# A change to a kernel

A Trainium2 kernel in Tile for eight cores. Each change is traced through the code before it is run; then its result is given, and at the end why.

## The inputs

From the reference program:

~~~python
kernel_name = 'mk_decoder_postln_d1_seqx_r4_e13aba'
~~~

The reference program's inputs, by name, type and shape, before any split over the cores:

~~~text
x: bfloat16 [32, 112, 256]
ctx_1024: bfloat16 [32, 375, 256]
L0_attn_Wq: bfloat16 [256, 256]
L0_attn_bq: bfloat16 [256]
L0_attn_Wk: bfloat16 [256, 256]
L0_attn_bk: bfloat16 [256]
L0_attn_Wv: bfloat16 [256, 256]
L0_attn_bv: bfloat16 [256]
L0_attn_Wo: bfloat16 [256, 256]
L0_attn_bo: bfloat16 [256]
L0_xattn_Wq: bfloat16 [256, 256]
L0_xattn_bq: bfloat16 [256]
L0_xattn_Wk: bfloat16 [256, 256]
L0_xattn_bk: bfloat16 [256]
L0_xattn_Wv: bfloat16 [256, 256]
L0_xattn_bv: bfloat16 [256]
L0_xattn_Wo: bfloat16 [256, 256]
L0_xattn_bo: bfloat16 [256]
L0_ffn_w_gate: bfloat16 [768, 256]
L0_ffn_w_up: bfloat16 [768, 256]
L0_ffn_w_down: bfloat16 [256, 768]
~~~

## The kernel

This version passes the check below. Parts that the changes do not touch are left out, as marked.

~~~python
import numpy as np
import ml_dtypes
from concourse import mybir
import concourse.bass as bass
F32 = mybir.dt.float32
BF = mybir.dt.bfloat16
I16 = mybir.dt.int16
AF = mybir.ActivationFunctionType
OP = mybir.AluOpType
AX = mybir.AxisListType
GROUPS = [list(range(8))]
ALL8 = ("core_a", "core_b", "hbm")
NB, L, S, D, H, DI = 4, 112, 375, 256, 16, 768
ST = 3
SP = S // ST
# ... lines 16 to 22 left out
        "L0_ffn_w_down": (None, ALL8),
    }
def _consts():
    slopes = (np.float32(1.0) / np.float32(2.0) ** (np.arange(H, dtype=np.float32) / np.float32(H))).astype(np.float32)
    kb = np.zeros((128, 4, L), np.float32)
    rel = (np.arange(L) - (L - 1)).astype(np.float64)
    for m in range(4):
        for g in range(4):
            rest = 4.0 * slopes[m * 4 + g].astype(np.float64) * rel
            for t in range(3):
                part = rest.astype(np.float32).astype(ml_dtypes.bfloat16).astype(np.float64)
                kb[32 * g + 16 + t, m] = part.astype(np.float32)
                rest = rest - part
    par = (np.arange(128) // 16) % 2
    mask = np.stack([par == 0, par == 1], 1).astype(np.float32)
    onesd = np.zeros((128, 3, 16), np.float32)
    onesd[:, 0] = 1.0
    onesd[:, 2] = 1.0
    ident = np.eye(128, dtype=np.float32)
    ia = np.zeros((128, L), np.float32)
    ia[:L] = np.eye(L)
    ia[L] = 1.0
# ... lines 45 to 51 stand in the diff
    g = lambda n: ins[n][tuple(slice(None) for _ in ins[n].shape)]
    c1_np, c2_np = _consts()
    c1_d = nc.inline_tensor(c1_np, name="c1_tab")
    c2_d = nc.inline_tensor(c2_np, name="c2_tab")
    w_loc = nc.dram_tensor("ffn_gu_loc", [128, 384], BF)
    w_all = nc.dram_tensor("ffn_gu_all", [8, 128, 384], BF)
    d_loc = nc.dram_tensor("ffn_d_loc", [96, 256], BF)
    d_all = nc.dram_tensor("ffn_d_all", [8, 96, 256], BF)
    from contextlib import ExitStack
# ... lines 61 to 67 stand in the diff
        U32 = mybir.dt.uint32
        junk = ap.tile([128, 512], BF, name="junk")
        nc.vector.memset(junk[:].bitcast(U32), 0)
        wpad = ap.tile([128, 2, 2, H, 32], BF, name="wpad")
# ... lines 72 to 79 stand in the diff
        nc.gpsimd.memset(neghalf[:], -0.5)
        fw = ap.tile([128, 704], BF, name="fw")
        nc.gpsimd.memset(fw[:].bitcast(U32), 0)
        xs = cp.tile([L + 1, NB, D], BF, name="xs")
        nc.sync.dma_start(out=xs[:L], in_=g("x").rearrange("b p c -> p b c"))
        identb_t = cp.tile([128, 128], BF, name="identb")
        nc.scalar.dma_start(out=identb_t[:], in_=c1_d[:])
        identb = identb_t[:]
        def wload(eng, name):
            t = cp.tile([128, 2, D], BF, name="w_" + name)
            eng.dma_start(out=t[:], in_=g(name).rearrange("(k p) n -> p k n", p=128))
            return t
        wq_s = wload(nc.sync, "L0_attn_Wq")
        wk_s = wload(nc.scalar, "L0_attn_Wk")
        c2 = cp.tile([128, 48 + 4 * L + L + 2], BF, name="c2")
        nc.sync.dma_start(out=c2[:], in_=c2_d[:])
        onesd = c2[:, 0:48]
        kb = c2[:, 48:48 + 4 * L].rearrange("p (m j) -> p m j", m=4)
        ia = c2[:, 48 + 4 * L:48 + 5 * L]
        mask = c2[:, 48 + 5 * L:48 + 5 * L + 2]
        bqv = g("L0_attn_bq").rearrange("(m h d) -> h d m", m=4, h=4)
        for i in range(4):
            (nc.sync if i % 2 else nc.scalar).dma_start(out=bqp16[32 * i:32 * i + 16, :], in_=bqv[i])
        wv_s = wload(nc.scalar, "L0_attn_Wv")
        ctxs = ap.tile([SP, NB, ST, D], BF, name="ctxs")
        def ctx_load(b):
            nc.sync.dma_start(out=ctxs[:, b], in_=g("ctx_1024")[b].rearrange("(p t) c -> p t c", t=ST))
        ctx_load(0)
        wk_c = wload(nc.scalar, "L0_xattn_Wk")
        brow = cp.tile([128, 2, D], BF, name="brow")
        nc.gpsimd.dma_start(out=brow[:, 0], in_=g("L0_attn_bv").partition_broadcast(128))
        wv_c = wload(nc.scalar, "L0_xattn_Wv")
        ctx_load(1)
        bcol16 = cp.tile([128, 2], BF, name="bcol16")
        nc.gpsimd.dma_start(out=bcol16[:], in_=g("L0_xattn_bk").rearrange("(k p) -> p k", p=128))
        nc.gpsimd.dma_start(out=brow[:, 1], in_=g("L0_xattn_bv").partition_broadcast(128))
        nc.gpsimd.dma_start(out=xs[L:L + 1, :, :], in_=g("L0_attn_bo").unsqueeze(0).unsqueeze(0).to_broadcast([1, NB, D]))
        wo_s = wload(nc.sync, "L0_attn_Wo")
        wq_c = wload(nc.sync, "L0_xattn_Wq")
        ctx_load(2)
        wo_c = wload(nc.sync, "L0_xattn_Wo")
        ctx_load(3)
        x1 = cp.tile([L + 1, NB, D], BF, name="x1")
        nc.gpsimd.dma_start(out=x1[L:L + 1, :, :], in_=g("L0_xattn_bo").unsqueeze(0).unsqueeze(0).to_broadcast([1, NB, D]))
        nc.gpsimd.dma_start(out=fw[0:96, 0:256], in_=g("L0_ffn_w_gate"))
        nc.gpsimd.dma_start(out=fw[0:96, 256:512], in_=g("L0_ffn_w_up"))
        nc.gpsimd.dma_start(out=fw[:, 512:704].rearrange("p (k i) -> p k i", k=2), in_=g("L0_ffn_w_down").rearrange("(k p) i -> p k i", p=128))
        identf_t = cp.tile([128, 128], F32, name="identf")
        nc.gpsimd.tensor_copy(identf_t[:], identb)
        identf = identf_t[:]
        bqp = cp.tile([128, 4], F32, name="bqp")
        nc.vector.tensor_copy(bqp[:], bqp16[:])
        bcol = cp.tile([128, 2], F32, name="bcol")
        xT = ap.tile([128, 2, NB * L], BF, name="xT")
        ctxT = ap.tile([128, 2, NB, ST, SP], BF, name="ctxT")
        qT = ap.tile([128, 4, NB * L], BF, name="qT")
# ... lines 136 to 141 stand in the diff
        wg = cp.tile([128, 4, 8, 96], BF, name="wg")
        wd = cp.tile([128, 6, D], BF, name="wd")
        ps1 = ExitStack()
        pmm = ps1.enter_context(tc.tile_pool(name="pmm", bufs=4, space=bass.MemoryType.PSUM))
        psc = ps1.enter_context(tc.tile_pool(name="psc", bufs=2, space=bass.MemoryType.PSUM))
        def mm_tile(shape, dt=F32):
            return pmm.tile(shape, dt, name="mm", tag="mm")
# ... lines 149 to 202 stand in the diff
            ag = sm.tile([L, 2], F32, name="ag")
            nc.vector.bn_aggr(ag[:], st[:])
            ve = sm.tile([L, 1], F32, name="ve")
            nc.vector.tensor_scalar(ve[:], ag[:, 1:2], 1e-5, None, OP.add)
# ... lines 207 to 389 stand in the diff
        ones2 = cp.tile([2, 128], F32, name="ones2")
        nc.gpsimd.memset(ones2[:], 1.0 / QMAX)
        pf = es.enter_context(tc.tile_pool(name="pf", bufs=6, space=bass.MemoryType.PSUM, reuse_waits="tile"))
        pe = es.enter_context(tc.tile_pool(name="pe", bufs=2, space=bass.MemoryType.PSUM, reuse_waits="tile"))
        def gmax(mx, n, name, floor):
            P = mx.shape[0]
            tp = pe.tile([n, 128], F32, name="ex", tag="ex")
            nc.tensor.transpose(tp[:, :P], mx, identf[:P, :P])
            snd = cp.tile([n, 1], F32, name="snd_" + name)
            nc.vector.tensor_reduce(snd[:], tp[:, :P], AX.X, OP.max)
            rcv = cp.tile([n, 9], F32, name="rcv_" + name)
            if floor is None:
                nc.gpsimd.memset(rcv[:, 8:9], 1e-12 * QMAX)
            else:
                nc.vector.tensor_scalar(rcv[:, 8:9], floor[:n], 1e-12 * QMAX, None, OP.mult)
            with tc.collective(replica_groups=GROUPS, shared_outs=[rcv[:, 0:8]], sems=1) as cc:
                (rs_,) = cc.sems
                inc = cc.remote_dma_broadcast_einops(rcv[:, 0:8], snd[:], remote_sem=rs_, repeat="R p f -> S p (R f)")
                cc.wait_inc(rs_, inc, acquire=[rcv[:, 0:8]])
            sc = cp.tile([128, n], F32, name="s_" + name)
            if n == 1:
                bc = pe.tile([128, 9], F32, name="ex3", tag="ex")
                nc.tensor.matmul(bc[:], ones1[:], rcv[:], start=True, stop=True)
                nc.vector.tensor_reduce(sc[:], bc[:], AX.X, OP.max)
            else:
                dg = cp.tile([n, n, 9], F32, name="dg_" + name)
                nc.vector.tensor_tensor(dg[:], rcv[:].unsqueeze(1).to_broadcast([n, n, 9]), identf[:n, :n].unsqueeze(2).to_broadcast([n, n, 9]), OP.mult)
                bc = pe.tile([128, n, 9], F32, name="ex3", tag="ex")
                nc.tensor.matmul(bc[:].rearrange("p a r -> p (a r)"), ones2[:n], dg[:].rearrange("p a r -> p (a r)"), start=True, stop=True)
                nc.vector.tensor_reduce(sc[:], bc[:], AX.X, OP.max)
            inv = cp.tile([128, n], F32, name="i_" + name)
            nc.vector.reciprocal(inv[:], sc[:])
            return sc, inv
        N = NB * L
        mx1 = sm.tile([L, 1], F32, name="mx1")
        nc.vector.tensor_reduce(mx1[:], x2m[:], AX.X, OP.max)
        s1, i1_ = gmax(mx1[:], 1, "x", None)
        xqi = fp.tile([128, 2, N], I16, name="xqi")
        xqb = fp.tile([128, 2, N], BF, name="xqb")
        for k in range(2):
            nc.vector.tensor_scalar(xqi[:, k], x2T[:, k], i1_[:], None, OP.mult)
            nc.vector.tensor_scalar(xqb[:, k], xqi[:, k], s1[:], None, OP.mult)
        fj = fp.tile([128, 512], BF, name="fjunk")
        nc.gpsimd.memset(fj[:].bitcast(U32), 0)
        warm(7, fj, pf.tile([128, 512], F32, name="pt", tag="pt"))
        gu = [fp.tile([128, 6, N], BF, name="gate_b"), fp.tile([128, 6, N], BF, name="up_b")]
        m2 = fp.tile([128, 2, 6], F32, name="m2")
        for u in range(2):
            for j in range(6):
                pt = pf.tile([128, N], F32, name="pt", tag="pt")
                for k in range(2):
                    nc.tensor.matmul(pt[:], wg[:, 2 * k + u].rearrange("p r c -> p (r c)")[:, j * 128:(j + 1) * 128], xqb[:, k], start=k == 0, stop=k == 1)
                nc.scalar.copy(gu[u][:, j], pt[:])
                nc.vector.tensor_reduce(m2[:, u, j:j + 1], gu[u][:, j], AX.X, OP.max, apply_absolute_value=True)
        mx2 = sm.tile([128, 2], F32, name="mx2")
        nc.vector.tensor_reduce(mx2[:], m2[:], AX.X, OP.max)
        s2, i2_ = gmax(mx2[:], 2, "gu", None)
        gi = fp.tile([128, 6, N], I16, name="gi")
        ui = fp.tile([128, 6, N], I16, name="ui")
# ... lines 449 to 455 left out
        for j in range(0, 6, HB):
            nc.vector.tensor_scalar(fl(gi, j), fl(gu[0], j), i2_[:, 0:1], None, OP.mult)
            nc.scalar.activation(fl(sg, j), fl(gi, j), AF.Sigmoid, scale=s2[:, 0:1])
        for j in range(0, 6, HB):
            nc.vector.tensor_scalar(fl(ui, j), fl(gu[1], j), i2_[:, 1:2], None, OP.mult)
        t3 = fp.tile([128, 1], F32, name="t3")
        nc.vector.tensor_scalar(t3[:], s2[:, 0:1], 1.0 / 65536.0, None, OP.mult)
        t3r = fp.tile([128, 1], F32, name="t3r")
        nc.vector.reciprocal(t3r[:], t3[:])
        def absmax(src, j, dst, tag):
            n = HB * N
            a = fp.tile([128, n], I16, name="am_" + tag, tag="am", bufs=2)
            nc.vector.tensor_scalar(a[:], fl(src, j).bitcast(I16), 0x7FFF, None, OP.bitwise_and)
            v = a[:].bitcast(BF)
            lvl = 0
            while n > 224:
                n //= 2
                o_ = fp.tile([128, n], BF, name=f"am{lvl}_" + tag, tag=f"am{lvl}", bufs=2)
# ... lines 474 to 476 left out
            nc.vector.tensor_reduce(dst, v, AX.X, OP.max)
        for j in range(0, 6, HB):
            nc.vector.tensor_scalar(fl(si, j), fl(sg, j), 65536.0, 65535.0, OP.mult, OP.min)
            nc.vector.tensor_tensor(fl(g2, j), fl(si, j), fl(gi, j), OP.mult)
            absmax(g2, j, m3[:, j // HB:j // HB + 1], "g")
        mx3 = sm.tile([128, 1], F32, name="mx3")
        nc.vector.tensor_reduce(mx3[:], m3[:], AX.X, OP.max)
        s3, f3 = gmax(mx3[:], 1, "g2", t3r)
        g3 = fp.tile([128, 6, N], I16, name="g3")
# ... lines 486 to 497 left out
        s4u, f4 = gmax(mx4[:], 1, "o", t4r)
# ... lines 499 to 505 left out
        warm(7, fj, pf.tile([128, 512], F32, name="pt", tag="pt"))
        yb = fp.tile([L, NB, D], BF, name="yb")
        for b in range(NB):
            py = pf.tile([L, D], F32, name="py", tag="pt")
# ... lines 510 to 515 left out
        with tc.collective(replica_groups=GROUPS, shared_outs=[ya[:]], sems=1) as cc:
            (rs_,) = cc.sems
            inc = cc.remote_dma_broadcast_einops(ya[:], yb[:].rearrange("p b c -> p (b c)"), remote_sem=rs_, repeat="R p f -> S p R f")
            cc.wait_inc(rs_, inc, acquire=[ya[:]])
        ov = out.rearrange("(r b) p c -> p r b c", r=8)
        for r in range(8):
            eng = nc.sync if r % 2 == 0 else nc.scalar
            eng.dma_start(out=ov[:, r], in_=ya[:, r].rearrange("p (b c) -> p b c", b=NB))
~~~

## The check

Each version is built for the chip and then run in the instruction-level simulator with its race detector on. The run must end, and the outputs must be finite and agree with the reference within bounds. A version can fail by a data race, a semaphore race, a deadlock, NaN or inf, wrong values, a read of memory that it has not written, or a refusal by the build. The simulator fills memory that was never written with NaN and refuses most reads of bytes that still belong to an earlier tile. Tile gives a tile its slot at its first write; tiles of one tag take their slots in the order in which the code first writes them, while other ready work may be reordered; a deadlock over slots is found when the kernel is built.

## Change 1, to the kernel above

~~~diff
--- before.py
+++ after.py
@@ -45,7 +45,88 @@
     c1 = ident.astype(ml_dtypes.bfloat16)
     c2 = np.concatenate([onesd.reshape(128, 48), kb.reshape(128, 4 * L), ia, mask], 1).astype(ml_dtypes.bfloat16)
     return c1, c2
-ZPE = {(b, t) for b in range(4) for t in range(3) if t != 0}
+class Plan:
+    def __init__(self, slots):
+        self.tasks, self.slots = {}, slots
+    def add(self, name, eng, dur, fn, deps=(), alloc=None, uses=(), at=0, boost=0):
+        engs = eng if isinstance(eng, dict) else {eng: dur}
+        self.tasks[name] = dict(name=name, engs=engs, fn=fn, deps=list(deps), alloc=alloc, uses=list(uses), at=at, boost=boost)
+    def order(self):
+        T = self.tasks
+        owner = {t["alloc"][1]: n for n, t in T.items() if t["alloc"]}
+        users = {}
+        for n, t in T.items():
+            for u in t["uses"]:
+                t["deps"].append(owner[u])
+                users.setdefault(u, []).append(n)
+        succ = {n: [] for n in T}
+        for n, t in T.items():
+            for d in t["deps"]:
+                succ[d].append(n)
+        tail = {}
+        def path(n):
+            if n not in tail:
+                tail[n] = min(T[n]["engs"].values()) + max([150 + path(s) for s in succ[n]], default=0)
+            return tail[n]
+        for n in T:
+            path(n)
+        lat = lambda e: 200 if e == "PE" else 150
+        free, end, on, out = {}, {}, {}, []
+        slot_free = {p: [0] * k for p, k in self.slots.items()}
+        held = {}
+        left = {u: set(v) for u, v in users.items()}
+        todo = dict(T)
+        while todo:
+            best = None
+            for n, t in todo.items():
+                if any(d not in end for d in t["deps"]):
+                    continue
+                ready = max([t["at"]] + [end[d] + (0 if on[d] == "PE" and list(t["engs"]) == ["PE"] else lat(on[d])) for d in t["deps"]])
+                if t["alloc"]:
+                    sf = slot_free[t["alloc"][0]]
+                    if not sf:
+                        continue
+                    ready = max(ready, min(sf))
+                for e, d in t["engs"].items():
+                    st = max(ready, free.get(e, 0))
+                    key = (st - t["boost"] - min(400, 0), -tail[n])
+                    cand = (st, st + d, n, e)
+                    if best is None:
+                        best = (cand, tail[n] + t["boost"])
+                    else:
+                        (bs, be, bn, beng), bt = best
+                        if bn == n:
+                            if st + d < be:
+                                best = (cand, tail[n] + t["boost"])
+                        elif e == beng:
+                            hi, lo = (st, bs) if tail[n] + t["boost"] > bt else (bs, st)
+                            mine = tail[n] + t["boost"] > bt
+                            if (mine and st <= bs + 60) or (not mine and st + 60 < bs):
+                                best = (cand, tail[n] + t["boost"])
+                        elif st < bs:
+                            best = (cand, tail[n] + t["boost"])
+            assert best is not None, list(todo)
+            (st, en, n, e), _ = best
+            t = todo.pop(n)
+            free[e], end[n], on[n] = en, en, e
+            out.append((st, len(out), t, e))
+            if t["alloc"]:
+                p, tok = t["alloc"]
+                sf = slot_free[p]
+                sf.remove(min(sf))
+                held[tok] = p
+            for u in t["uses"]:
+                left[u].discard(n)
+                if not left[u]:
+                    slot_free[held[u]].append(max(end[x] for x in users[u]) + 180)
+        out.sort(key=lambda r: r[:2])
+        return out
+    def emit(self):
+        oo=self.order(); print('PLANEND',max(r[0] for r in oo)); tot={}
+        for r in oo: tot[r[3]]=tot.get(r[3],0)+r[2]['engs'][r[3]]; print('PL',int(r[0]),r[3],r[2]['name'],r[2]['engs'][r[3]])
+        print('TOT',tot)
+        for _, _, t, e in oo:
+            t["fn"](e)
 def kernel(tc, ins, outs):
     nc = tc.nc
     out = outs[0]
@@ -61,7 +142,7 @@
     with ExitStack() as es:
         cp = es.enter_context(tc.tile_pool(name="cp", bufs=1))
         wk = es.enter_context(tc.tile_pool(name="wk", bufs=2))
-        sm = es.enter_context(tc.tile_pool(name="sm", bufs=4))
+        sm = es.enter_context(tc.tile_pool(name="sm", bufs=8))
         as_ = ExitStack()
         ap = as_.enter_context(tc.tile_pool(name="ap", bufs=1))
         aw = as_.enter_context(tc.tile_pool(name="aw", bufs=2))
@@ -72,8 +153,8 @@
         nc.gpsimd.memset(wpad[:].rearrange("p a k h e -> p (a k h) e")[:, :, 16:32].bitcast(U32), 0)
         bqp16 = ap.tile([128, 4], BF, name="bqp16")
         nc.vector.memset(bqp16[:], 1.0)
-        vs = ap.tile([L, NB, 8, 3, 16], BF, name="vs")
-        nc.gpsimd.memset(vs[:].rearrange("p b a c d -> p (b a) c d")[:, :, 1].bitcast(U32), 0)
+        vs = ap.tile([L, NB, H, 17], BF, name="vs")
+        nc.gpsimd.memset(vs[:].rearrange("p b h d -> p (b h) d")[:, :, 16:17], 1.0)
         vcd = ap.tile([SP, NB, ST, 8, 3, 16], BF, name="vcd")
         nc.gpsimd.memset(vcd[:].rearrange("p b t a c d -> p (b t a) c d")[:, :, 1].bitcast(U32), 0)
         neghalf = cp.tile([128, 1], F32, name="neghalf")
@@ -136,6 +217,8 @@
         kT = ap.tile([128, 4, NB * L], BF, name="kT")
         kcT = ap.tile([128, 2, NB, ST, SP], BF, name="kcT")
         vc = ap.tile([SP, NB, ST, D], BF, name="vc")
+        rzs = ap.tile([L, NB, H], F32, name="rzs")
+        zc = ap.tile([SP, NB, ST, 2, 4, 2], F32, name="zc")
         x2 = cp.tile([L, NB, D], F32, name="x2")
         x2m = cp.tile([L, NB], F32, name="x2m")
         x2T = cp.tile([128, 2, NB * L], F32, name="x2T")
@@ -149,54 +232,277 @@
         def warm(n, src, pool_tile):
             for _ in range(n):
                 nc.tensor.matmul(pool_tile[:, :512], src[:, 0:128], src[:, 0:512], start=True, stop=True)
-        warm(5, junk, mm_tile([128, 512]))
+        PLAN = Plan({"mm": 4, "sc": 2})
+        add = PLAN.add
+        P_ = {}
+        W_ = {}
+        def mm(tok, shape, dt=F32):
+            P_[tok] = mm_tile(shape, dt)
+            return P_[tok]
+        def copy(e, dst, src_):
+            if e == "ACT":
+                nc.scalar.copy(dst, src_)
+            else:
+                nc.vector.tensor_copy(dst, src_)
+        mmul = nc.tensor.matmul
+        def t_warm(e):
+            warm(5, junk, mm("warm", [128, 512]))
+        add("warm", "PE", 2100, t_warm, alloc=("mm", "warm"))
+        add("warm_", "SP", 0, lambda e: None, uses=["warm"])
+        xsb, idb = xs, identb
         for k in range(2):
-            tp = mm_tile([128, NB * L], BF)
-            for b in range(NB):
-                nc.tensor.transpose(tp[:, b * L:(b + 1) * L], xs[:L, b, k * 128:(k + 1) * 128], identb[:L, :L])
-            if k == 0:
-                nc.vector.tensor_copy(xT[:, k], tp[:])
-            else:
-                nc.scalar.copy(xT[:, k], tp[:])
+            def f(e, k=k):
+                tp = mm(f"xt{k}", [128, NB * L], BF)
+                for b in range(NB):
+                    nc.tensor.transpose(tp[:, b * L:(b + 1) * L], xs[:L, b, k * 128:(k + 1) * 128], identb[:L, :L])
+            add(f"xt{k}", "PE", 500, f, alloc=("mm", f"xt{k}"), at=2400, deps=["warm"])
+            add(f"xT{k}", {"DVE": 300} if k == 0 else {"ACT": 424}, 0, lambda e, k=k: copy(e, xT[:, k], P_[f"xt{k}"][:]), uses=[f"xt{k}"], at=0 if k == 0 else 6600 - 424)
         for i, w in enumerate([wq_s, wk_s]):
-            nc.vector.tensor_copy(wpad[:, i, :, :, 0:16], w[:].rearrange("p k (h d) -> p k h d", h=H))
+            add(f"wpad{i}", "DVE", 202, lambda e, i=i, w=w: nc.vector.tensor_copy(wpad[:, i, :, :, 0:16], w[:].rearrange("p k (h d) -> p k h d", h=H)), at=3700)
+        add("bqp", "DVE", 70, lambda e: nc.vector.tensor_copy(bqp[:], bqp16[:]), at=6000)
+        add("bcol", "DVE", 70, lambda e: nc.vector.tensor_copy(bcol[:], bcol16[:]), at=6000)
         for m in range(4):
-            pq = mm_tile([128, NB * L])
+            for i, nm in enumerate("qk"):
+                def f(e, m=m, i=i, nm=nm):
+                    p = mm(f"p{nm}{m}", [128, NB, L])
+                    for k in range(2):
+                        mmul(p[:].rearrange("p b j -> p (b j)"), wpad[:, i, k].rearrange("p h e -> p (h e)")[:, m * 128:(m + 1) * 128], xT[:, k], start=k == 0, stop=k == 1)
+                add(f"p{nm}{m}", "PE", 380, f, deps=["xT0", "xT1", f"wpad{i}"], alloc=("mm", f"p{nm}{m}"))
+            add(f"qT{m}", "ACT", 518, lambda e, m=m: nc.scalar.activation(qT[:, m], P_[f"pq{m}"][:].rearrange("p b j -> p (b j)"), AF.Identity, bias=bqp[:, m:m + 1], scale=1.0), deps=["bqp"], uses=[f"pq{m}"])
+            add(f"kT{m}", "DVE", 535, lambda e, m=m: nc.vector.tensor_tensor(kT[:, m].rearrange("p (b j) -> p b j", b=NB), P_[f"pk{m}"][:], kb[:, m].unsqueeze(1).to_broadcast([128, NB, L]), OP.add), uses=[f"pk{m}"])
+        def vsl(t, h):
+            v = t.rearrange("p a c d -> p a (c d)")
+            return v[:, h // 2, 16 * (h % 2):16 * (h % 2) + 32]
+        sp16 = lambda a: a.rearrange("p (h d) -> p h d", h=H)
+        sp4 = lambda a: a.rearrange("p (a c d) -> p a c d", a=8, c=2)
+        def add_ln(pre, py_tok, b, dst, deps_dst):
+            def f1(e):
+                W_[pre + "st"] = sm.tile([L, 6], F32, name="st")
+                nc.vector.bn_stats(W_[pre + "st"][:], P_[py_tok][:])
+            def f2(e):
+                W_[pre + "ag"] = sm.tile([L, 2], F32, name="ag")
+                nc.vector.bn_aggr(W_[pre + "ag"][:], W_[pre + "st"][:])
+            def f3(e):
+                W_[pre + "ve"] = sm.tile([L, 1], F32, name="ve")
+                nc.vector.tensor_scalar(W_[pre + "ve"][:], W_[pre + "ag"][:, 1:2], 1e-5, None, OP.add)
+            def f4(e):
+                W_[pre + "rs"] = sm.tile([L, 1], F32, name="rs")
+                nc.gpsimd.tensor_tensor(W_[pre + "rs"][:], W_[pre + "ve"][:], neghalf[:L], OP.pow)
+            def f5(e):
+                nc.vector.tensor_scalar(dst, P_[py_tok][:], W_[pre + "ag"][:, 0:1], W_[pre + "rs"][:], OP.subtract, OP.mult)
+            add(pre + "bn", "DVE", 331, f1, uses=[py_tok])
+            add(pre + "ag", "DVE", 75, f2, deps=[pre + "bn"])
+            add(pre + "ve", "DVE", 69, f3, deps=[pre + "ag"])
+            add(pre + "rs", "POOL", 505, f4, deps=[pre + "ve"])
+            add(pre + "ln", "DVE", 452, f5, deps=[pre + "rs"] + deps_dst, uses=[py_tok])
+        e_s, e_c, qc = {}, {}, {}
+        for b in range(NB):
+            bs = slice(b * L, (b + 1) * L)
+            def f(e, b=b, bs=bs):
+                pv = mm(f"pv{b}", [L, D])
+                for k in range(2):
+                    mmul(pv[:], xT[:, k, bs], wv_s[:, k], start=k == 0, stop=k == 1)
+            add(f"pv{b}", "PE", 220, f, deps=["xT0", "xT1"], alloc=("mm", f"pv{b}"), at=6500)
+            add(f"vs{b}", "DVE", 335, lambda e, b=b: nc.vector.tensor_tensor(vs[:, b, :, 0:16], sp16(P_[f"pv{b}"][:]), sp16(brow[:L, 0]), OP.add), uses=[f"pv{b}"], at=6500)
+            for gp in range(2):
+                def f(e, b=b, gp=gp, bs=bs):
+                    sp = psc.tile([128, 2, 512], F32, name="sc", tag="sc")
+                    P_[f"ss{b}{gp}"] = sp
+                    for m in range(4):
+                        for gg in range(2):
+                            r = 32 * (gp * 2 + gg)
+                            mmul(sp[:L, gg, m * L:(m + 1) * L], kT[r:r + 32, m, bs], qT[r:r + 32, m, bs], start=True, stop=True)
+                def fe(e, b=b, gp=gp):
+                    if b not in e_s:
+                        e_s[b] = ap.tile([L, 4, 4, L], BF, name=f"e_s{b}")
+                    nc.scalar.activation(e_s[b][:, gp * 2:gp * 2 + 2].rearrange("p g m q -> p g (m q)"), P_[f"ss{b}{gp}"][:L, :, :4 * L], AF.Exp, scale=0.25)
+                add(f"ss{b}{gp}", "PE", 330, f, deps=[f"qT{m}" for m in range(4)] + [f"kT{m}" for m in range(4)], alloc=("sc", f"ss{b}{gp}"))
+                add(f"se{b}{gp}", "ACT", 798, fe, uses=[f"ss{b}{gp}"])
+            def f(e, b=b):
+                uz = mm(f"uz{b}", [L, H, 17])
+                for h in range(H):
+                    mmul(uz[:, h], e_s[b][:, h % 4, h // 4], vs[:, b, h], start=True, stop=True)
+            add(f"uz{b}", "PE", 1000, f, deps=[f"se{b}0", f"se{b}1", f"vs{b}"], alloc=("mm", f"uz{b}"))
+            add(f"rs{b}", "DVE", 169, lambda e, b=b: nc.vector.reciprocal(rzs[:, b], P_[f"uz{b}"][:, :, 16]), uses=[f"uz{b}"])
+            def f(e, b=b):
+                W_[f"an{b}"] = aw.tile([L, H, 16], BF, name="an", bufs=4)
+                nc.vector.tensor_tensor(W_[f"an{b}"][:], P_[f"uz{b}"][:, :, 0:16], rzs[:, b].unsqueeze(2).to_broadcast([L, H, 16]), OP.mult)
+            add(f"an{b}", "DVE", 330, f, deps=[f"rs{b}"], uses=[f"uz{b}"])
+            def f(e, b=b):
+                tp = mm(f"at_{b}", [128, 2, L], BF)
+                an = W_[f"an{b}"][:].rearrange("p h d -> p (h d)")
+                for k in range(2):
+                    nc.tensor.transpose(tp[:, k], an[:, k * 128:(k + 1) * 128], identb[:L, :L])
+            add(f"at_{b}", "PE", 110, f, deps=[f"an{b}"], alloc=("mm", f"at_{b}"))
+            def f(e, b=b):
+                W_[f"at{b}"] = aw.tile([128, 2, L], BF, name="at", bufs=4)
+                copy(e, W_[f"at{b}"][:], P_[f"at_{b}"][:])
+            add(f"at{b}", {"DVE": 181, "ACT": 260}, 0, f, uses=[f"at_{b}"])
+            def f(e, b=b):
+                py = mm(f"py{b}", [L, D])
+                for k in range(2):
+                    mmul(py[:], W_[f"at{b}"][:, k], wo_s[:, k], start=k == 0, stop=False)
+                mmul(py[:], ia[:L + 1], xs[:, b], start=False, stop=True)
+            add(f"py{b}", "PE", 330, f, deps=[f"at{b}"], alloc=("mm", f"py{b}"))
+            add_ln(f"s{b}", f"py{b}", b, x1[:L, b], [])
+            def f(e, b=b):
+                tp = mm(f"x1t{b}", [128, 2, L], BF)
+                for k in range(2):
+                    nc.tensor.transpose(tp[:, k], x1[:L, b, k * 128:(k + 1) * 128], identb[:L, :L])
+            add(f"x1t{b}", "PE", 110, f, deps=[f"s{b}ln"], alloc=("mm", f"x1t{b}"))
+            def f(e, b=b):
+                W_[f"x1T{b}"] = aw.tile([128, 2, L], BF, name="x1T", bufs=4)
+                copy(e, W_[f"x1T{b}"][:], P_[f"x1t{b}"][:])
+            add(f"x1T{b}", {"DVE": 181, "ACT": 260}, 0, f, uses=[f"x1t{b}"])
+            def f(e, b=b):
+                pq = mm(f"pc{b}", [128, 2, L])
+                for m in range(2):
+                    for k in range(2):
+                        mmul(pq[:, m], wq_c[:, k, m * 128:(m + 1) * 128], W_[f"x1T{b}"][:, k], start=k == 0, stop=k == 1)
+            add(f"pc{b}", "PE", 200, f, deps=[f"x1T{b}"], alloc=("mm", f"pc{b}"))
+            def f(e, b=b):
+                q = ap.tile([128, 2, 2, L], BF, name=f"qc{b}")
+                nc.vector.tensor_tensor(q[:], P_[f"pc{b}"][:].unsqueeze(2).to_broadcast([128, 2, 2, L]), mask.unsqueeze(1).unsqueeze(3).to_broadcast([128, 2, 2, L]), OP.mult)
+                qc[b] = q
+            add(f"qc{b}", "DVE", 535, f, uses=[f"pc{b}"])
+            t0 = [7500, 8500, 10500, 12000][b]
             for k in range(2):
-                nc.tensor.matmul(pq[:], wpad[:, 0, k].rearrange("p h e -> p (h e)")[:, m * 128:(m + 1) * 128], xT[:, k], start=k == 0, stop=k == 1)
-            nc.scalar.activation(qT[:, m], pq[:], AF.Identity, bias=bqp[:, m:m + 1], scale=1.0)
-            pk = mm_tile([128, NB, L])
+                def f(e, b=b, k=k):
+                    tp = mm(f"ct{b}{k}", [128, ST, 128], BF)
+                    for t in range(ST):
+                        nc.tensor.transpose(tp[:, t, :SP], ctxs[:, b, t, k * 128:(k + 1) * 128], identb[:SP, :SP])
+                add(f"ct{b}{k}", "PE", 170, f, alloc=("mm", f"ct{b}{k}"), at=t0, deps=["xt0"])
+                add(f"cT{b}{k}", {"DVE": 260, "ACT": 363}, 0, lambda e, b=b, k=k: copy(e, ctxT[:, k, b], P_[f"ct{b}{k}"][:, :, :SP]), uses=[f"ct{b}{k}"])
+            for m in range(2):
+                def f(e, b=b, m=m):
+                    pk = mm(f"ck{b}{m}", [128, ST * SP])
+                    for k in range(2):
+                        mmul(pk[:], wk_c[:, k, m * 128:(m + 1) * 128], ctxT[:, k, b].rearrange("p t s -> p (t s)"), start=k == 0, stop=k == 1)
+                def fk(e, b=b, m=m):
+                    dst, src_ = kcT[:, m, b].rearrange("p t s -> p (t s)"), P_[f"ck{b}{m}"][:]
+                    if e == "ACT":
+                        nc.scalar.activation(dst, src_, AF.Identity, bias=bcol[:, m:m + 1], scale=1.0)
+                    else:
+                        nc.vector.tensor_scalar(dst, src_, bcol[:, m:m + 1], None, OP.add)
+                add(f"ck{b}{m}", "PE", 320, f, deps=[f"cT{b}0", f"cT{b}1"], alloc=("mm", f"ck{b}{m}"))
+                add(f"kc{b}{m}", {"ACT": 457, "DVE": 516}, 0, fk, deps=["bcol"], uses=[f"ck{b}{m}"])
+            for t in range(ST):
+                def f(e, b=b, t=t):
+                    pv = mm(f"cv{b}{t}", [SP, D])
+                    for k in range(2):
+                        mmul(pv[:], ctxT[:, k, b, t], wv_c[:, k], start=k == 0, stop=k == 1)
+                add(f"cv{b}{t}", "PE", 220, f, deps=[f"cT{b}0", f"cT{b}1"], alloc=("mm", f"cv{b}{t}"))
+                add(f"vc{b}{t}", "DVE", 335, lambda e, b=b, t=t: nc.vector.tensor_tensor(vc[:, b, t], P_[f"cv{b}{t}"][:], brow[:SP, 1], OP.add), uses=[f"cv{b}{t}"])
+            for t in range(ST):
+                for gp in range(2):
+                    def f(e, b=b, t=t, gp=gp):
+                        sp = psc.tile([128, 2, 512], F32, name="sc", tag="sc")
+                        P_[f"cs{b}{t}{gp}"] = sp
+                        for m in range(2):
+                            for gg in range(2):
+                                r = 32 * (gp * 2 + gg)
+                                mmul(sp[:SP, gg, m * 2 * L:(m + 1) * 2 * L], kcT[r:r + 32, m, b, t], qc[b][r:r + 32, m].rearrange("p a l -> p (a l)"), start=True, stop=True)
+                    def fe(e, b=b, t=t, gp=gp):
+                        if b not in e_c:
+                            e_c[b] = ap.tile([SP, ST, 4, 2, 2, L], BF, name=f"e_c{b}")
+                        nc.scalar.activation(e_c[b][:, t, gp * 2:gp * 2 + 2].rearrange("p g m a l -> p g (m a l)"), P_[f"cs{b}{t}{gp}"][:SP, :, :4 * L], AF.Exp, scale=0.25)
+                    add(f"cs{b}{t}{gp}", "PE", 330, f, deps=[f"qc{b}", f"kc{b}0", f"kc{b}1"], alloc=("sc", f"cs{b}{t}{gp}"))
+                    add(f"ce{b}{t}{gp}", "ACT", 798, fe, uses=[f"cs{b}{t}{gp}"])
+                def f(e, b=b, t=t):
+                    pz = mm(f"cz{b}{t}", [128, H, 14])
+                    ev = e_c[b][:, t].rearrange("p g m a l -> p (g m a) l")
+                    for c in range(8):
+                        mmul(pz[:], identb[:SP, :], ev[:, :, c * 14:(c + 1) * 14], start=c == 0, stop=c == 7)
+                add(f"cz{b}{t}", "PE", 760, f, deps=[f"ce{b}{t}0", f"ce{b}{t}1"], alloc=("mm", f"cz{b}{t}"))
+                def f(e, b=b, t=t):
+                    nc.vector.tensor_reduce(zc[:, b, t].rearrange("p m g a -> p g m a"), P_[f"cz{b}{t}"][:SP].rearrange("p (g m a) j -> p g m a j", g=4, m=2), AX.X, OP.add)
+                add(f"zr{b}{t}", "DVE", 298, f, uses=[f"cz{b}{t}"])
+                def f(e, b=b, t=t):
+                    W_[f"rz{b}{t}"] = aw.tile([SP, H], F32, name="rzc", bufs=12)
+                    nc.vector.reciprocal(W_[f"rz{b}{t}"][:], zc[:, b, t].rearrange("p m g a -> p (m g a)"))
+                add(f"rz{b}{t}", "DVE", 169, f, deps=[f"zr{b}{t}"])
+                def f(e, b=b, t=t):
+                    r4 = W_[f"rz{b}{t}"][:].rearrange("p (a c) -> p a c", c=2).unsqueeze(3).to_broadcast([SP, 8, 2, 16])
+                    nc.gpsimd.tensor_tensor(vcd[:, b, t, :, 0:3:2, :], vc[:, b, t].rearrange("p (a c d) -> p a c d", a=8, c=2), r4, OP.mult)
+                add(f"vd{b}{t}", "POOL", 569, f, deps=[f"rz{b}{t}", f"vc{b}{t}"])
+            def f(e, b=b):
+                u = mm(f"cu{b}", [128, 2, L])
+                for m in range(2):
+                    for gg in range(4):
+                        i = 0
+                        for t in range(ST):
+                            for p2 in range(2):
+                                mmul(u[32 * gg:32 * gg + 32, m], vsl(vcd[:, b, t], m * 8 + gg * 2 + p2), e_c[b][:, t, gg, m, p2], start=i == 0, stop=i == 5, tile_position=(0, 32 * gg))
+                                i += 1
+            add(f"cu{b}", "PE", 620, f, deps=[f"vd{b}{t}" for t in range(ST)], alloc=("mm", f"cu{b}"))
+            def f(e, b=b):
+                W_[f"ca{b}"] = aw.tile([128, 2, L], BF, name="atc", bufs=4)
+                copy(e, W_[f"ca{b}"][:], P_[f"cu{b}"][:])
+            add(f"ca{b}", {"DVE": 181, "ACT": 260}, 0, f, uses=[f"cu{b}"])
+            def f(e, b=b):
+                py = mm(f"cy{b}", [L, D])
+                for k in range(2):
+                    mmul(py[:], W_[f"ca{b}"][:, k], wo_c[:, k], start=k == 0, stop=False)
+                mmul(py[:], ia[:L + 1], x1[:, b], start=False, stop=True)
+            add(f"cy{b}", "PE", 330, f, deps=[f"ca{b}"], alloc=("mm", f"cy{b}"))
+            add_ln(f"c{b}", f"cy{b}", b, x2[:, b], [])
+            add(f"xm{b}", "DVE", 331, lambda e, b=b: nc.vector.tensor_reduce(x2m[:, b:b + 1], x2[:, b], AX.X, OP.max, apply_absolute_value=True), deps=[f"c{b}ln"])
+            def f(e, b=b):
+                tp = mm(f"x2t{b}", [128, 2, L])
+                for k in range(2):
+                    nc.tensor.transpose(tp[:, k], x2[:, b, k * 128:(k + 1) * 128], identf[:L, :L])
+            add(f"x2t{b}", "PE", 400, f, deps=[f"c{b}ln"], alloc=("mm", f"x2t{b}"))
+            add(f"x2T{b}", {"ACT": 260, "DVE": 300}, 0, lambda e, b=b, bs=bs: copy(e, x2T[:, :, bs], P_[f"x2t{b}"][:]), uses=[f"x2t{b}"])
+        fwv = fw[:].rearrange("p (n e) -> p n e", e=32)
+        am = ap.tile([128, 22], F32, name="am")
+        ws = ap.tile([128, 22], F32, name="ws")
+        wi = ap.tile([128, 22], F32, name="wi")
+        wqi = ap.tile([128, 22, 32], I16, name="wqi")
+        wdq = ap.tile([128, 22, 32], BF, name="wdq")
+        gup = ap.tile([128, 2, 2, 96], BF, name="gup")
+        dnp = ap.tile([96, 2, 128], BF, name="dnp")
+        wdf = wdq[:].rearrange("p n e -> p (n e)")
+        add("am", "DVE", 802, lambda e: nc.vector.tensor_reduce(am[:], fwv, AX.X, OP.max, apply_absolute_value=True), at=13000)
+        add("ws", "DVE", 80, lambda e: nc.vector.tensor_scalar(ws[:], am[:], 1.0 / 7.0, 1e-12, OP.mult, OP.max), deps=["am"])
+        add("wi", "DVE", 206, lambda e: nc.vector.reciprocal(wi[:], ws[:]), deps=["ws"])
+        bc3 = lambda a: a.unsqueeze(2).to_broadcast([128, 22, 32])
+        add("wqi", "POOL", 1315, lambda e: nc.gpsimd.tensor_tensor(wqi[:], fwv, bc3(wi[:]), OP.mult), deps=["wi"])
+        add("wdq", "POOL", 1315, lambda e: nc.gpsimd.tensor_tensor(wdq[:], wqi[:], bc3(ws[:]), OP.mult), deps=["wqi"])
+        def f(e):
+            tpw = mm("tpw", [128, 2, 2, 96], BF)
             for k in range(2):
-                nc.tensor.matmul(pk[:].rearrange("p b j -> p (b j)"), wpad[:, 1, k].rearrange("p h e -> p (h e)")[:, m * 128:(m + 1) * 128], xT[:, k], start=k == 0, stop=k == 1)
-            nc.vector.tensor_tensor(kT[:, m].rearrange("p (b j) -> p b j", b=NB), pk[:], kb[:, m].unsqueeze(1).to_broadcast([128, NB, L]), OP.add)
-        def self_v(b):
-            pv = mm_tile([L, D])
+                for u in range(2):
+                    nc.tensor.transpose(tpw[:, k, u], wdf[0:96, u * 256 + k * 128:u * 256 + (k + 1) * 128], identb[:96, :96])
+        add("tpw", "PE", 200, f, deps=["wdq"], alloc=("mm", "tpw"))
+        add("gup", {"DVE": 270, "ACT": 380}, 0, lambda e: copy(e, gup[:], P_["tpw"][:]), uses=["tpw"])
+        def f(e):
+            tpd = mm("tpd", [96, 2, 128], BF)
             for k in range(2):
-                nc.tensor.matmul(pv[:], xT[:, k, b * L:(b + 1) * L], wv_s[:, k], start=k == 0, stop=k == 1)
-            sp4 = lambda a: a.rearrange("p (a c d) -> p a c d", a=8, c=2)
-            nc.vector.tensor_tensor(vs[:, b, :, 0:3:2, :], sp4(pv[:]), sp4(brow[:L, 0]), OP.add)
-        def ctx_prep(b):
-            for k in range(2):
-                tp = mm_tile([128, ST, 128], BF)
-                for t in range(ST):
-                    nc.tensor.transpose(tp[:, t, :SP], ctxs[:, b, t, k * 128:(k + 1) * 128], identb[:SP, :SP])
-                if b < 2 and k == 1:
-                    nc.scalar.copy(ctxT[:, k, b], tp[:, :, :SP])
-                else:
-                    nc.vector.tensor_copy(ctxT[:, k, b], tp[:, :, :SP])
-            for m in range(2):
-                pk = mm_tile([128, ST * SP])
-                for k in range(2):
-                    nc.tensor.matmul(pk[:], wk_c[:, k, m * 128:(m + 1) * 128], ctxT[:, k, b].rearrange("p t s -> p (t s)"), start=k == 0, stop=k == 1)
-                if m == 0 or b < 1:
-                    nc.scalar.activation(kcT[:, m, b].rearrange("p t s -> p (t s)"), pk[:], AF.Identity, bias=bcol[:, m:m + 1], scale=1.0)
-                else:
-                    nc.vector.tensor_scalar(kcT[:, m, b].rearrange("p t s -> p (t s)"), pk[:], bcol[:, m:m + 1], None, OP.add)
-            for t in range(ST):
-                pv = mm_tile([SP, D])
-                for k in range(2):
-                    nc.tensor.matmul(pv[:], ctxT[:, k, b, t], wv_c[:, k], start=k == 0, stop=k == 1)
-                nc.vector.tensor_tensor(vc[:, b, t], pv[:], brow[:SP, 1], OP.add)
+                nc.tensor.transpose(tpd[:, k], wdf[:, 512 + k * 96:512 + (k + 1) * 96], identb)
+        add("tpd", "PE", 120, f, deps=["wdq"], alloc=("mm", "tpd"))
+        add("dnp", {"DVE": 200, "ACT": 280}, 0, lambda e: copy(e, dnp[:], P_["tpd"][:]), uses=["tpd"])
+        def f(e):
+            nc.sync.dma_start(out=w_loc[:], in_=gup[:].rearrange("p k u c -> p (k u c)"))
+            nc.sync.dma_start(out=d_loc[:], in_=dnp[:].rearrange("p k c -> p (k c)"))
+        add("wst", "SP", 1200, f, deps=["gup", "dnp"])
+        def f(e):
+            with tc.collective(replica_groups=GROUPS, shared_outs=[w_all[:], d_all[:]], sems=1) as cc:
+                (recv,) = cc.sems
+                i1 = cc.remote_dma_broadcast_einops(w_all[:].flatten(), w_loc[:].flatten(), remote_sem=recv, repeat="R c -> S (R c)")
+                i2 = cc.remote_dma_broadcast_einops(d_all[:].flatten(), d_loc[:].flatten(), remote_sem=recv, repeat="R c -> S (R c)")
+                cc.wait_inc(recv, i1 + i2, acquire=[w_all[:], d_all[:]])
+        add("wbc", "POOL", 600, f, deps=["wst", "wst_"])
+        add("wst_", "DMA", 2500, lambda e: None, deps=["wst"])
+        def f(e):
+            for k4 in range(4):
+                nc.sync.dma_start(out=wg[:, k4], in_=w_all[:, :, k4 * 96:(k4 + 1) * 96].rearrange("r p c -> p r c"))
+            nc.sync.dma_start(out=wd[:], in_=d_all[:].rearrange("r i n -> (r i) n").rearrange("(j p) n -> p j n", p=128))
+        add("wld", "SP", 3000, f, deps=["wbc"])
+        ET = mybir.EngineType
+        with tc.manual_schedule(engines={ET.PE, ET.Activation, ET.DVE, ET.Pool}):
+            PLAN.emit()
+        ps1.close()
+        as_.close()
         def layernorm(h, dst):
             st = sm.tile([L, 6], F32, name="st")
             nc.vector.bn_stats(st[:], h)
@@ -207,183 +513,6 @@
             rs = sm.tile([L, 1], F32, name="rs")
             nc.gpsimd.tensor_tensor(rs[:], ve[:], neghalf[:L], OP.pow)
             nc.vector.tensor_scalar(dst, h, ag[:, 0:1], rs[:], OP.subtract, OP.mult)
-        qc = {}
-        es_t = {}
-        def self_scores(b):
-            e = aw.tile([L, 4, 4, L], BF, name="e_s")
-            for gp in range(2):
-                sp = psc.tile([128, 2, 512], F32, name="sc", tag="sc")
-                for m in range(4):
-                    for gg in range(2):
-                        r = 32 * (gp * 2 + gg)
-                        nc.tensor.matmul(sp[:L, gg, m * L:(m + 1) * L], kT[r:r + 32, m, b * L:(b + 1) * L], qT[r:r + 32, m, b * L:(b + 1) * L], start=True, stop=True)
-                nc.scalar.activation(e[:, gp * 2:gp * 2 + 2].rearrange("p g m q -> p g (m q)"), sp[:L, :, :4 * L], AF.Exp, scale=0.25)
-            es_t[b] = e
-        def vsl(t, h):
-            v = t.rearrange("p a c d -> p a (c d)")
-            return v[:, h // 2, 16 * (h % 2):16 * (h % 2) + 32]
-        def self_out(b):
-            e = es_t[b]
-            uz = mm_tile([128, 2, 2, L])
-            for half in range(2):
-                for kind in range(2):
-                    for cg in range(4):
-                        for p2 in range(2):
-                            h = half * 8 + cg * 2 + p2
-                            w = vsl(vs[:, b], h) if kind == 0 else onesd[:L, 16 * p2:16 * p2 + 32]
-                            nc.tensor.matmul(uz[32 * cg:32 * cg + 32, half, kind], w, e[:, h % 4, h // 4], start=p2 == 0, stop=p2 == 1, tile_position=(0, 32 * cg))
-            rz = aw.tile([128, 2, L], F32, name="rz")
-            nc.vector.reciprocal(rz[:], uz[:, :, 1])
-            at = aw.tile([128, 2, L], BF, name="at")
-            nc.vector.tensor_tensor(at[:], uz[:, :, 0], rz[:], OP.mult)
-            py = mm_tile([L, D])
-            for k in range(2):
-                nc.tensor.matmul(py[:], at[:, k], wo_s[:, k], start=k == 0, stop=False)
-            nc.tensor.matmul(py[:], ia[:L + 1], xs[:, b], start=False, stop=True)
-            layernorm(py[:], x1[:L, b])
-            tp = mm_tile([128, 2, L], BF)
-            for k in range(2):
-                nc.tensor.transpose(tp[:, k], x1[:L, b, k * 128:(k + 1) * 128], identb[:L, :L])
-            x1T = aw.tile([128, 2, L], BF, name="x1T")
-            nc.vector.tensor_copy(x1T[:], tp[:])
-            pq = mm_tile([128, 2, L])
-            for m in range(2):
-                for k in range(2):
-                    nc.tensor.matmul(pq[:, m], wq_c[:, k, m * 128:(m + 1) * 128], x1T[:, k], start=k == 0, stop=k == 1)
-            q = ap.tile([128, 2, 2, L], BF, name=f"qc{b}")
-            nc.vector.tensor_tensor(q[:], pq[:].unsqueeze(2).to_broadcast([128, 2, 2, L]), mask.unsqueeze(1).unsqueeze(3).to_broadcast([128, 2, 2, L]), OP.mult)
-            qc[b] = q
-        ec_t = {}
-        def cross_scores(b, t):
-            if t == 0:
-                ec_t[b] = aw.tile([SP, ST, 4, 2, 2, L], BF, name="e_c")
-            e = ec_t[b]
-            for gp in range(2):
-                sp = psc.tile([128, 2, 512], F32, name="sc", tag="sc")
-                for m in range(2):
-                    for gg in range(2):
-                        r = 32 * (gp * 2 + gg)
-                        nc.tensor.matmul(sp[:SP, gg, m * 2 * L:(m + 1) * 2 * L], kcT[r:r + 32, m, b, t], qc[b][r:r + 32, m].rearrange("p a l -> p (a l)"), start=True, stop=True)
-                nc.scalar.activation(e[:, t, gp * 2:gp * 2 + 2].rearrange("p g m a l -> p g (m a l)"), sp[:SP, :, :4 * L], AF.Exp, scale=0.25)
-        def cross_z(b, t):
-            ev = ec_t[b][:, t].rearrange("p g m a l -> p (g m a) l")
-            z = aw.tile([SP, 2, 4, 2], F32, name="z")
-            zv = z[:].rearrange("p m g a -> p g m a")
-            if (b, t) in ZPE:
-                pz = mm_tile([128, H, 14])
-                for c in range(8):
-                    nc.tensor.matmul(pz[:], identb[:SP, :], ev[:, :, c * 14:(c + 1) * 14], start=c == 0, stop=c == 7)
-                nc.vector.tensor_reduce(zv, pz[:SP].rearrange("p (g m a) j -> p g m a j", g=4, m=2), AX.X, OP.add)
-            else:
-                z1 = aw.tile([SP, H, 56], BF, name="z1")
-                nc.vector.tensor_tensor(z1[:], ev[:, :, 0:56], ev[:, :, 56:112], OP.add)
-                z2 = aw.tile([SP, H, 28], BF, name="z2")
-                nc.vector.tensor_tensor(z2[:], z1[:, :, 0:28], z1[:, :, 28:56], OP.add)
-                z3 = aw.tile([SP, H, 14], BF, name="z3")
-                nc.vector.tensor_tensor(z3[:], z2[:, :, 0:14], z2[:, :, 14:28], OP.add)
-                nc.vector.tensor_reduce(zv, z3[:].rearrange("p (g m a) j -> p g m a j", g=4, m=2), AX.X, OP.add)
-            rz = aw.tile([SP, H], F32, name="rzc")
-            nc.vector.reciprocal(rz[:], z[:].rearrange("p m g a -> p (m g a)"))
-            r4 = rz[:].rearrange("p (a c) -> p a c", c=2).unsqueeze(3).to_broadcast([SP, 8, 2, 16])
-            nc.gpsimd.tensor_tensor(vcd[:, b, t, :, 0:3:2, :], vc[:, b, t].rearrange("p (a c d) -> p a c d", a=8, c=2), r4, OP.mult)
-        def cross_out(b):
-            e = ec_t[b]
-            u = mm_tile([128, 2, L])
-            for m in range(2):
-                for gg in range(4):
-                    i = 0
-                    for t in range(ST):
-                        for p2 in range(2):
-                            nc.tensor.matmul(u[32 * gg:32 * gg + 32, m], vsl(vcd[:, b, t], m * 8 + gg * 2 + p2), e[:, t, gg, m, p2], start=i == 0, stop=i == 5, tile_position=(0, 32 * gg))
-                            i += 1
-            at = aw.tile([128, 2, L], BF, name="atc")
-            nc.vector.tensor_copy(at[:], u[:])
-            py = mm_tile([L, D])
-            for k in range(2):
-                nc.tensor.matmul(py[:], at[:, k], wo_c[:, k], start=k == 0, stop=False)
-            nc.tensor.matmul(py[:], ia[:L + 1], x1[:, b], start=False, stop=True)
-            layernorm(py[:], x2[:, b])
-            nc.vector.tensor_reduce(x2m[:, b:b + 1], x2[:, b], AX.X, OP.max, apply_absolute_value=True)
-            tp = mm_tile([128, 2, L])
-            for k in range(2):
-                nc.tensor.transpose(tp[:, k], x2[:, b, k * 128:(k + 1) * 128], identf[:L, :L])
-            nc.scalar.copy(x2T[:, :, b * L:(b + 1) * L], tp[:])
-        def ffn_weights():
-            fwv = fw[:].rearrange("p (n e) -> p n e", e=32)
-            am = ap.tile([128, 22], F32, name="am")
-            nc.vector.tensor_reduce(am[:], fwv, AX.X, OP.max, apply_absolute_value=True)
-            ws = ap.tile([128, 22], F32, name="ws")
-            nc.vector.tensor_scalar(ws[:], am[:], 1.0 / 7.0, 1e-12, OP.mult, OP.max)
-            wi = ap.tile([128, 22], F32, name="wi")
-            nc.vector.reciprocal(wi[:], ws[:])
-            wqi = ap.tile([128, 22, 32], I16, name="wqi")
-            nc.gpsimd.tensor_tensor(wqi[:], fwv, wi[:].unsqueeze(2).to_broadcast([128, 22, 32]), OP.mult)
-            wdq = ap.tile([128, 22, 32], BF, name="wdq")
-            nc.gpsimd.tensor_tensor(wdq[:], wqi[:], ws[:].unsqueeze(2).to_broadcast([128, 22, 32]), OP.mult)
-            wdf = wdq[:].rearrange("p n e -> p (n e)")
-            gup = ap.tile([128, 2, 2, 96], BF, name="gup")
-            tpw = mm_tile([128, 2, 2, 96], BF)
-            for k in range(2):
-                for u in range(2):
-                    nc.tensor.transpose(tpw[:, k, u], wdf[0:96, u * 256 + k * 128:u * 256 + (k + 1) * 128], identb[:96, :96])
-            nc.vector.tensor_copy(gup[:], tpw[:])
-            dnp = ap.tile([96, 2, 128], BF, name="dnp")
-            tpd = mm_tile([96, 2, 128], BF)
-            for k in range(2):
-                nc.tensor.transpose(tpd[:, k], wdf[:, 512 + k * 96:512 + (k + 1) * 96], identb)
-            nc.vector.tensor_copy(dnp[:], tpd[:])
-            nc.sync.dma_start(out=w_loc[:], in_=gup[:].rearrange("p k u c -> p (k u c)"))
-            nc.sync.dma_start(out=d_loc[:], in_=dnp[:].rearrange("p k c -> p (k c)"))
-            with tc.collective(replica_groups=GROUPS, shared_outs=[w_all[:], d_all[:]], sems=1) as cc:
-                (recv,) = cc.sems
-                i1 = cc.remote_dma_broadcast_einops(w_all[:].flatten(), w_loc[:].flatten(), remote_sem=recv, repeat="R c -> S (R c)")
-                i2 = cc.remote_dma_broadcast_einops(d_all[:].flatten(), d_loc[:].flatten(), remote_sem=recv, repeat="R c -> S (R c)")
-                cc.wait_inc(recv, i1 + i2, acquire=[w_all[:], d_all[:]])
-            for k4 in range(4):
-                nc.sync.dma_start(out=wg[:, k4], in_=w_all[:, :, k4 * 96:(k4 + 1) * 96].rearrange("r p c -> p r c"))
-            nc.sync.dma_start(out=wd[:], in_=d_all[:].rearrange("r i n -> (r i) n").rearrange("(j p) n -> p j n", p=128))
-        self_scores(0)
-        self_v(0)
-        self_v(1)
-        nc.vector.tensor_copy(bcol[:], bcol16[:])
-        ctx_prep(0)
-        self_scores(1)
-        self_out(0)
-        self_v(2)
-        self_scores(2)
-        ctx_prep(1)
-        self_out(1)
-        cross_scores(0, 0)
-        self_v(3)
-        self_scores(3)
-        cross_scores(0, 1)
-        self_out(2)
-        cross_z(0, 0)
-        cross_scores(0, 2)
-        ctx_prep(2)
-        cross_z(0, 1)
-        cross_scores(1, 0)
-        self_out(3)
-        cross_z(0, 2)
-        cross_scores(1, 1)
-        cross_out(0)
-        cross_z(1, 0)
-        cross_scores(1, 2)
-        ctx_prep(3)
-        cross_z(1, 1)
-        ffn_weights()
-        for b in range(2, 4):
-            cross_scores(b, 0)
-            cross_z(b - 1, 2)
-            cross_scores(b, 1)
-            cross_out(b - 1)
-            cross_z(b, 0)
-            cross_scores(b, 2)
-            cross_z(b, 1)
-        cross_z(3, 2)
-        cross_out(3)
-        ps1.close()
-        as_.close()
         fp = es.enter_context(tc.tile_pool(name="fp", bufs=1, reuse_waits="tile"))
         ones1 = cp.tile([1, 128], F32, name="ones1")
         nc.gpsimd.memset(ones1[:], 1.0 / QMAX)
~~~

### Trace

1. The hunks in order.
   - `ZPE` goes; class `Plan` arrives (host-side list scheduler, and `print` calls).
   - `sm` goes from 4 to 8 bufs.
   - `vs` becomes `[L, NB, H, 17]` with column 16 set to 1.0.
   - New `rzs` and `zc` in `ap`.
   - Everything from `warm(5, junk, ...)` to the weight gather becomes tasks. Tag `mm` keeps 4 PSUM banks, and `sc` keeps 2 tiles of 2 banks.
   - `e_s{b}` and `e_c{b}` move to `ap`, one tile per batch. `an`, `at`, `x1T` and `atc` have 4 bufs in `aw`, and `rzc` has 12.
   - Self attention gets a new output path (`uz`, `rs`, `an`, `at_`).
   - All twelve `cross_z` take the matmul path.
   - Emission runs inside `tc.manual_schedule(engines={PE, Activation, DVE, Pool})`.
   - The old helper functions and their call list go.

2. Can `order()` stop on its assert? It asserts only when no task is eligible: a dependency is missing, or no entry of `slot_free` exists. Each PSUM token's readers are `copy`, `kT`, `rs`/`an`, `bn`/`ln`, `ce`, `zr` and the like. None of these has an `alloc`, and the extra dependencies of readers are `bqp`, `bcol` or the `ag`/`ve`/`rs` chain, which also take no slot. So four held `mm` banks can always be drained. Every token has at least one user; even `warm` has `warm_`. The forward reference of `wbc` to `wst_` is resolved after all adds, with no cycle: `wst`, `wst_`, `wbc`, `wld`.

3. Do names collide? `pq0`, `pk0`, `pv0`, `py0`, `pc0` differ. `rs0` differs from `s0rs`, `at_0` from `at0`, `xt0` from `xT0`, `ss00` from `cs000`. Loop variables are bound as defaults (`b=b`, `m=m`, `gp=gp`), and `add_ln` makes a fresh scope for `dst`, `pre` and `py_tok`. No late binding remains.

4. Does emission keep writers before readers? A task starts at or after the end of every dependency, and `out.sort(key=lambda r: r[:2])` breaks ties by pick order, so a dependency comes first.
   - First trip, b=0: `xt0`, `xT0`, `pq0`/`pk0`, `qT0`/`kT0`, `ss00`, `se00`, `uz0` with `vs0`.
   - Middle trip, b=2: `py2`, `s2ln`, `x1t2`, `x1T2`, `pc2`, `qc2`, `cs2..`, `ce2..`, `cz2..`, `zr`, `rz`, `vd`, `cu2`.
   - Last trip: `cy3` reads `x1[:, 3]`, written by `s3ln`, which is reached through `ca3`, `cu3`, `vd`, the scores, and `qc3`.
   - `x2t3` and `xm3` depend on `c3ln`.
   - `bcol` is written before any `kc`. `bqp` is written both by the kept copy and by a task, with the same values.

5. Can the in-order engines deadlock over `mm`? An allocation removes `min(sf)` and starts no earlier than that time, which is the maximum end of the former tile's users plus 180. Those users therefore start earlier and are emitted earlier. At any allocation at most three other `mm` tiles still have users to come, so one of four slots has been fully consumed by preceding instructions. The same counting covers `sc` with two slots. With slots taken from a free pool, the emitted sequence is one complete legal order for all engines. Were slots rotated strictly by age instead, a long-lived `py` (bn, Pool pow, ln) could block a younger tile whose DVE copy comes before that ln; the described allocator takes from a free pool, and what `manual_schedule` does to the choice is not printed. This stays the main residual risk.

6. Tag counts elsewhere. `st`, `ag`, `ve`, `rs` are each allocated 4 + 4 = 8 times against 8 bufs. `rzc` is allocated 12 times against 12; `an`, `at`, `x1T`, `atc` 4 against 4. None of these reuses a slot during the plan. The new `layernorm` definition is never called.

7. Is there room? `e_s` is 16·112·2 = 3584 bytes, four times 14336. `e_c` is 3·16·112·2 = 10752, four times 43008. Adding the printed `ap` tiles gives roughly 120 KiB, `cp` at that time some 35 KiB, and `aw` and the rest some 10 KiB. That lies far under the about 208 KiB which the Trainium skill (SBUF) calls usable. `as_.close()` still precedes `fp`.

8. Is the new self output right? `ss` has keys on partitions and queries in columns, so `e_s[b][:, h % 4, h // 4]` as lhsT with `vs[:, b, h]` as rhs gives queries by 17. Head h = 4m+g matches the `m*4+g` of `_consts`. Column 16 is the sum of the exponentials, since the memset writes 1.0 there and `vs{b}` writes only 0:16. The tile takes 16·17·4 = 1088 bytes, one bank. Sixteen `start=True` matmuls share this bank; the Trainium skill (PSUM) says that the flag clears bits and not data, and no head accumulates over a second matmul, so earlier heads survive.

9. Normalisation and projection. `reciprocal(rzs[:, b], uz[:, :, 16])` reads `[112, 16]`; `an` multiplies PSUM by SBUF, one PSUM input only. Transposing `an[:, k*128:(k+1)*128]` puts channel k·128+p on partition p, which is `wo_s`'s layout. The BF tile `at_` is written in two runs of 112 elements, 224 bytes apart: even and word-aligned. The 34-byte rows of `vs` are element-aligned, and the operands are in SBUF. No illegal operand appears.

10. Cross path. `pz[:]` takes `identb[:SP, :]` and eight chunks of 14, `start` at c=0 and `stop` at c=7, all to the same 224 columns. Reducing to `zc[:, b, t]` and flattening `(m g a)` gives h = 8m+2g+a, as `vsl(..., m * 8 + gg * 2 + p2)` expects. The middle block of `vcd` keeps its zero memset. `vd` writes blocks 0 and 2 before `cu` reads them.

11. Pool, DVE and ACT legality. `rs` and `vd` on `nc.gpsimd` read only SBUF tiles, never PSUM. `copy` on either ACT or DVE reads PSUM and writes SBUF. `x2t` is an F32 transpose with `identf`. The reductions write F32.

12. The collective on Pool. `wbc` follows `wst` in emission; the sync stores of `gup` and `dnp` do not rely on Pool. Pool instructions emitted later, such as the remaining `vd`, wait behind the gather, but neither the gather's sources nor those of peers depend on them: `wst` needs `tpw`, `tpd` and earlier work only, and all eight cores run the same order. The wait can be met. `wld` then fills `wg` and `wd` before the FFN.

13. Removed waits: no explicit semaphore was in the removed blocks other than the gather's own `wait_inc`, which is carried over with `i1 + i2`. Tile derives the rest from the accesses.

14. Weighing. No access lacks a writer, and numerics keep F32 sums with bf16 weights as before. The riskiest new item is the fixed order on four `mm` banks; `ready = max(ready, min(sf))`, with frees appended only after the last user, closes it under free-pool allocation. The remaining doubt is a build-time slot deadlock or an unseen rule of `manual_schedule`. The prints change nothing on the device. The forecast is that the version should pass.

Verdict before the run: it passes the check (chance of passing: 71 in 100).

### Result

The version passed the check.

## Why change 1 passed

A near version deadlocked:

~~~text
concourse.bass_interp.DeadlockException: Deadlock detected!
Tile x1T_578 (needed by I-579, InstTensorCopy from kernel.py::243) is waiting for a slot of tag 'x1T' (without tag= or offset=, a tile's tag is its name) of pool 'aw' (bufs=3); all of that tag's slots are held by x1T_546, x1T_559, x1T_569.
Tile mm_600 (needed by I-601, InstMatmult from kernel.py::358) is waiting for a slot of tag 'mm' (without tag= or offset=, a tile's tag is its name) of pool 'pmm' (bufs=4); all of that tag's slots are held by mm_572, mm_580, mm_588, mm_596.
If the tiles on a line above must be live at the same time, raise bufs= for their tag or give some of them another tag.
[cut]
~~~

From that version to this one (the hunks that bear on the fault; 6 others are left out):

~~~diff
--- before.py
+++ after.py
@@ -349,5 +352,5 @@
             add(f"x1t{b}", "PE", 110, f, deps=[f"s{b}ln"], alloc=("mm", f"x1t{b}"))
             def f(e, b=b):
-                W_[f"x1T{b}"] = aw.tile([128, 2, L], BF, name="x1T", bufs=3)
+                W_[f"x1T{b}"] = aw.tile([128, 2, L], BF, name="x1T", bufs=4)
                 copy(e, W_[f"x1T{b}"][:], P_[f"x1t{b}"][:])
             add(f"x1T{b}", {"DVE": 181, "ACT": 260}, 0, f, uses=[f"x1t{b}"])
~~~

The place that could most easily have broken is slots outside PSUM. `Plan({"mm": 4, "sc": 2})` books slots for the PSUM tags only; tags of `aw` and `sm` never enter `order()`. An emitted order can therefore be sound for PSUM and still need more live `aw` tiles than exist.

The near run shows this. With `bufs=3`, x1T_578, needed by the copy I-579, finds x1T_546, x1T_559 and x1T_569 holding every slot. Each is released only after its readers, the `pc{b}` matmuls. The matmul I-601 waits for mm_600 while four `mm` tiles are held. Counted from the hunk header, line 358 is the `mmul(pq[:, m], ...)` line, so I-601 belongs to a `pc` task, which must read an `x1T` before that slot is released. Likely a held `mm` tile in turn waits for the blocked copy or for work behind it on that engine; the message does not name that pair, and its text is cut.

`x1T` is allocated once for each of four batches, so `W_[f"x1T{b}"] = aw.tile([128, 2, L], BF, name="x1T", bufs=4)` needs no release at all. The same holds for the other raised tags: 4 each for `an`, `at` and `atc`, 12 for `rzc`, 8 in the plan for each layernorm tag. Whether any of those deadlocks alone is not run. The deciding rule, a first write waiting for a free slot of its tag, comes from the message.

On a chip. No chip run of this version is shown, and a pass in the simulator leaves that open.

The trace in hindsight. Step 6 decided it: 8 against 8, 12 against 12 and 4 against 4 recount correctly, so those tags never wait for a release during the plan. Its closing sentence, "The new `layernorm` definition is never called", is not supported: the diff keeps that definition as unchanged lines, and the lines that fill `yb` (510 to 515) are not printed. Step 5 handles `mm`.

Two statements in step 12 are false. "Pool instructions emitted later, such as the remaining `vd`, wait behind the gather" is false of the gather's arrivals: by default `cc.wait_inc` executes nothing and holds no engine; later accesses to `w_all` and `d_all`, here the `wld` loads, wait for them. "the sync stores of `gup` and `dnp` do not rely on Pool": `tpw` and `tpd` depend on `wdq`, a Pool task.

Step 14's "numerics keep F32 sums with bf16 weights as before" is false for t = 0: `ZPE` left out t = 0, so those four sums went through the BF tiles `z1`, `z2` and `z3` before, and now they are accumulated in PSUM. Step 14 also ranks `mm` riskiest, while the near run's printed differing line is for the untracked tag `x1T`. Step 5's doubt about strict rotation rested on a guess about `manual_schedule`; the pass settles that this order builds.

To carry over. When a host-side scheduler fixes the emission order and books slots for some pool tags only, count the allocations of every other tag against its `bufs`; where they are equal, that tag cannot block the order.
